# A change to a kernel

A Trainium2 kernel in raw Bass. Each change is traced through the code before it is run; then its result is given, and at the end why.

## The inputs

The reference program's inputs, by name, type and shape:

~~~text
x: float32 [6250, 128]
src: int32 [200000]
dst: int32 [200000]
edge_weight: float32 [200000]
L0_gnn_enc_w1: float32 [16, 4]
L0_gnn_enc_b1: float32 [16]
L0_gnn_enc_w2: float32 [8, 16]
L0_gnn_enc_b2: float32 [8]
L0_gnn_in_w: float32 [128, 128]
L0_gnn_in_b: float32 [128]
L0_gnn_lin_w1: float32 [128, 128]
L0_gnn_att_src1: float32 [8, 16]
L0_gnn_att_dst1: float32 [8, 16]
L0_gnn_att_edge1: float32 [8, 16]
L0_gnn_lin_edge_w1: float32 [128, 8]
L0_gnn_bias1: float32 [128]
L0_gnn_lin_w2: float32 [128, 128]
L0_gnn_att_src2: float32 [8, 16]
L0_gnn_att_dst2: float32 [8, 16]
L0_gnn_att_edge2: float32 [8, 16]
L0_gnn_lin_edge_w2: float32 [128, 8]
L0_gnn_bias2: float32 [128]
L0_gnn_g1: float32 [128]
L0_gnn_bn1: float32 [128]
L0_gnn_g2: float32 [128]
L0_gnn_bn2: float32 [128]
L0_gnn_jk_w: float32 [128, 384]
L0_gnn_jk_b: float32 [128]
L1_gnn_msg_w: float32 [256, 128]
L1_gnn_msg_b: float32 [128]
L1_gnn_msg_g: float32 [128]
L1_gnn_msg_beta: float32 [128]
L1_gnn_upd_w: float32 [256, 128]
L1_gnn_upd_b: float32 [128]
L1_gnn_upd_g: float32 [128]
L1_gnn_upd_beta: float32 [128]
L1_gnn_gate_w: float32 [128, 1]
L1_gnn_gate_b: float32 [1]
~~~

## The kernel

This version passes the check below. Parts that the changes do not touch are left out, as marked.

~~~python
import concourse.bass as bass
from concourse import mybir
from contextlib import ExitStack, contextmanager
P = 128
N, E, F = 6250, 200000, 128
H, C = 8, 16
HID = 16
NB = -(-N // P)
NPAD = NB * P
LAST = N - (NB - 1) * P
TILES = -(-E // P)
G = 4
U = 4
AHEAD = 3
CH = P // H
SLOTS = -(-(TILES + NB - 1) // (CH * 1)) * CH
while SLOTS % (G * U):
    SLOTS += CH
TURNS = SLOTS // (G * U)
SPARE = AHEAD * G
SRC_SPARE = (U + 1) * G
KC = SLOTS // CH
TC = KC * P
SC = -(-SLOTS // P)
EROWS = SLOTS - (NB - 1)
BIG = 1e30
EPS = 1e-5
SLOPE = 0.2
ROW1 = F + F + H + 1
ROW2 = F + H
DCOL1 = F + H + 1
AW = F + H + H + 1
RF_ = max(NB * ROW1, (SLOTS + SPARE) * H)
REGION = -(-RF_ // 64) * 64
fp32, bf16, i32, i16 = mybir.dt.float32, mybir.dt.bfloat16, mybir.dt.int32, mybir.dt.int16
ALU = mybir.AluOpType
ACT = mybir.ActivationFunctionType
AX = mybir.AxisListType
ET = mybir.EngineType
ENGINES = [ET.Pool, ET.Activation, ET.PE, ET.DVE, ET.SP]
class Relay:
    def __init__(self, sem, by=1):
        self.sem, self.by, self.n = sem, by, 0
    def after(self, *engines):
        for e in engines:
            if self.n:
                e.wait_ge(self.sem, self.n)
    def done(self, instruction):
        instruction.then_inc(self.sem, self.by)
        self.n += self.by
    def step(self, engine, emit):
        self.after(engine)
        self.done(emit())
class Build:
    def __init__(self, nc, ctx):
        self.nc, self.ctx, self.sems, self.used = nc, ctx, ctx, []
        self.pool, self.act, self.pe, self.dve, self.sp = nc.gpsimd, nc.scalar, nc.tensor, nc.vector, nc.sync
        self.tick = {e: self.sem("tick_" + n) for n, e in
                     (("pool", self.pool), ("act", self.act), ("pe", self.pe), ("dve", self.dve), ("sp", self.sp))}
        self.arrived = [self.sem(f"rows_arrived{u}") for u in range(U)]
        self.arrived_before = [0] * U
    def sb(self, name, shape, dt=fp32):
        return self.ctx.enter_context(self.nc.sbuf_tensor(name, shape, dt))
    def dram(self, name, shape, dt=fp32):
        return self.nc.dram_tensor(name, shape, dt, kind="Internal").ap()
    @contextmanager
    def phase(self):
        self.used = []
        with ExitStack() as self.sems:
            yield
            self.barrier()
            for s in self.used:
                self.pool.sem_clear(s)
        self.barrier()
    def sem(self, name):
        s = self.sems.enter_context(self.nc.semaphore(name))
        self.used.append(s)
        return s
    def relay(self, name):
        return Relay(self.sem(name))
    def dmas(self, name):
        return Relay(self.sem(name), 16)
    def loop_wait(self, engine, sem, i, per, plus):
        if isinstance(i, int):
            engine.wait_ge(sem, i * per + plus)
        else:
            key = (engine, per, plus)
            if key not in self.turn_values:
                self.turn_values[key] = engine.snap(i * per + plus)
            engine.wait_ge(sem, self.turn_values[key])
        engine.sem_inc(self.tick[engine], 1)
    @contextmanager
    def turns(self):
        with self.nc.Fori(0, TURNS, engines=ENGINES) as i:
            self.turn_values = {}
            yield i
    def barrier(self):
        self.nc.all_engine_barrier()
def table(region, width, at=0):
    return region[:, at:at + NB * width].rearrange("p (b w) -> p b w", w=width)
def rows(dram):
    return dram.rearrange("(b p) w -> p b w", p=P)
def load_weights(K, D):
    nc, pool, pe, dve, sp, act = K.nc, K.pool, K.pe, K.dve, K.sp, K.act
    K.ident = K.sb("ident", [P, P])
    K.iota = K.sb("iota", [P, P])
    K.ones = K.sb("ones", [P, P])
    K.ident_bf = K.sb("ident_bf", [P, P], bf16)
    K.W1 = K.sb("W_node1", [P, F + 2 * H + F])
    K.W2 = K.sb("W_node2", [P, F + 2 * H])
    K.JK = K.sb("W_jk", [P, 3, F])
    K.WM = K.sb("W_msg_upd", [P, 4, F])
# ... lines 113 to 115 left out
    K.vecs = K.sb("vectors", [P, len(names), F])
    K.vec = {n: K.vecs[:, k, :] for k, n in enumerate(names)}
    K.gate_b = K.sb("gate_b", [P, 1])
    K.Wbd = K.sb("enc_w1_diag", [4 * CH, 2, P])
    K.b1rep = K.sb("enc_b1_rep", [P, 1])
    K.Vbd = K.sb("edge_alpha_diag", [P, 2, 2, P])
    K.Vrep = K.sb("edge_alpha_rep", [P, 2, H])
    K.ccol = K.sb("edge_alpha_const_col", [P, 2])
    K.crow = K.sb("edge_alpha_const_row", [P, 2, H])
    R = K.RA
    att = R[:, 0:6 * H].rearrange("p (m h) -> p m h", h=H)
    lin = R[:, 64:64 + 2 * F].rearrange("p (m f) -> p m f", f=F)
    edge = R[:, 320:320 + 2 * H].rearrange("p (m f) -> p m f", f=H)
    encw2 = R[0:H, 340:340 + HID]
    encb2 = R[0:H, 360:361]
    We = R[0:H, 368:368 + 2 * H].rearrange("p (m f) -> p m f", f=H)
    WeR = R[0:H, 400:400 + 2 * P].rearrange("p (m f) -> p m f", f=P)
    b2R = R[0:H, 660:660 + P]
    V = R[0:HID, 800:800 + 2 * H].rearrange("p (m f) -> p m f", f=H)
    made, loads, folded = K.relay("const_made"), K.dmas("weights_in"), K.relay("folded")
    made.done(pool.memset(K.ident[:, :], 0.0))
    made.done(pool.memset(K.ones[:, :], 1.0))
    made.done(pool.iota(K.iota[:, :], [[1, P]], base=0, channel_multiplier=0, allow_small_or_imprecise_dtypes=True))
    made.step(pool, lambda: pool.affine_select(out=K.ident[:, :], in_=K.ident[:, :], compare_op=ALU.not_equal,
                                               fill=1.0, base=0, pattern=[[-1, P]], channel_multiplier=1))
    zeroed = K.relay("diagonals_zeroed")
    zeroed.done(dve.memset(att, 0.0))
    zeroed.done(dve.memset(K.Wbd[:, :, :], 0.0))
    zeroed.done(dve.memset(K.Vbd[:, :, :, :], 0.0))
    zeroed.after(sp, act)
    queue = [sp, act]
    def load(dst, src):
        queue.reverse()
        loads.done(queue[0].dma_start(dst, src))
    for l in (1, 2):
        lw = f"L0_gnn_lin_w{l}"
        load((K.W1 if l == 1 else K.W2)[:, 0:F], D[lw + "_T"])
        load(lin[:, l - 1, :], D[lw])
        load(edge[:, l - 1, :], D[f"L0_gnn_lin_edge_w{l}"])
        for k, what in enumerate(("src", "dst", "edge")):
            for h in range(H):
                load(att[C * h:C * h + C, 3 * (l - 1) + k, h:h + 1],
                     D[f"L0_gnn_att_{what}{l}"][h:h + 1, :].rearrange("a c -> c a"))
    load(K.W1[:, F + 2 * H:], D["L0_gnn_in_w_T"])
    load(K.JK[:, :, :], D["L0_gnn_jk_w_T"].rearrange("(s f) o -> f s o", s=3))
    load(K.WM[:, 0:2, :], D["L1_gnn_msg_w"].rearrange("(s f) o -> f s o", s=2))
    load(K.WM[:, 2:4, :], D["L1_gnn_upd_w"].rearrange("(s f) o -> f s o", s=2))
    for n in names:
        load(K.vec[n], D[n].rearrange("(a f) -> a f", a=1).broadcast_to([P, F]))
    load(K.gate_b[:, :], D["L1_gnn_gate_b"].rearrange("(a f) -> a f", a=1).broadcast_to([P, 1]))
    load(encw2, D["L0_gnn_enc_w2"])
    load(encb2, D["L0_gnn_enc_b2"].rearrange("(a f) -> a f", f=1))
    for c in range(CH):
        q, d = divmod(c, CH // 2)
        load(K.Wbd[4 * c:4 * c + 4, q, HID * d:HID * d + HID], D["L0_gnn_enc_w1_T"])
    for d in range(CH // 2):
        load(K.b1rep[HID * d:HID * d + HID, :], D["L0_gnn_enc_b1"].rearrange("(a f) -> a f", f=1))
    loads.after(pe, dve)
    made.after(pe, dve)
    folded.done(dve.tensor_copy(K.ident_bf[:, :], K.ident[:, :]))
    means = R[:, 700:706]
    folded.done(dve.tensor_reduce(means[:, 0:4], K.WM[:, :, :], AX.X, ALU.add))
    folded.done(dve.tensor_reduce(means[:, 4:5], K.vec["L1_gnn_msg_b"], AX.X, ALU.add))
    folded.done(dve.tensor_reduce(means[:, 5:6], K.vec["L1_gnn_upd_b"], AX.X, ALU.add))
    folded.step(dve, lambda: dve.tensor_scalar(means, means, 1.0 / F, None, ALU.mult))
    folded.step(dve, lambda: dve.tensor_tensor(K.WM[:, :, :], K.WM[:, :, :], means[:, 0:4].unsqueeze(2).broadcast_to([P, 4, F]),
                                               ALU.subtract))
    for k, name in ((4, "L1_gnn_msg_b"), (5, "L1_gnn_upd_b")):
        folded.step(dve, lambda: dve.tensor_tensor(K.vec[name], K.vec[name], means[:, k:k + 1].broadcast_to([P, F]),
                                                   ALU.subtract))
    ps = K.ps
    for l in (0, 1):
        W = (K.W1, K.W2)[l]
        folded.step(pe, lambda: pe.matmul(ps[:, 0, 0:H], lin[:, l, :], att[:, 3 * l, :], start=True, stop=True))
        folded.step(pe, lambda: pe.matmul(ps[:, 1, 0:H], lin[:, l, :], att[:, 3 * l + 1, :], start=True, stop=True))
        folded.step(pe, lambda: pe.matmul(ps[0:H, 2, 0:H], edge[:, l, :], att[:, 3 * l + 2, :], start=True, stop=True))
        folded.step(dve, lambda: dve.tensor_copy(W[:, F:F + 2 * H].rearrange("p (m h) -> p m h", h=H), ps[:, 0:2, 0:H]))
        folded.step(dve, lambda: dve.tensor_copy(We[:, l, :], ps[0:H, 2, 0:H]))
        folded.step(dve, lambda: dve.tensor_copy(
            WeR[:, l, :].rearrange("p (c h) -> p c h", h=H), We[:, l, :].unsqueeze(1).broadcast_to([H, CH, H])))
        folded.step(dve, lambda: dve.tensor_copy(b2R, encb2.broadcast_to([H, P])))
        folded.step(pe, lambda: pe.matmul(ps[0:HID, 3, 0:H], encw2, We[:, l, :], start=True, stop=True))
        folded.step(pe, lambda: pe.matmul(ps[:, 4, 0:1], WeR[:, l, :], encb2, start=True, stop=True))
        folded.step(pe, lambda: pe.matmul(ps[:, 5, 0:H], b2R, We[:, l, :], start=True, stop=True))
        folded.step(dve, lambda: dve.tensor_copy(V[:, l, :], ps[0:HID, 3, 0:H]))
        folded.step(dve, lambda: dve.tensor_copy(K.ccol[:, l:l + 1], ps[:, 4, 0:1]))
        folded.step(dve, lambda: dve.tensor_copy(K.crow[:, l, :], ps[:, 5, 0:H]))
    folded.after(sp, act)
    for l in (0, 1):
        for c in range(CH):
            q, d = divmod(c, CH // 2)
            load(K.Vbd[HID * d:HID * d + HID, l, q, H * c:H * c + H], V[:, l, :])
        for d in range(CH // 2):
            load(K.Vrep[HID * d:HID * d + HID, l, :], V[:, l, :])
    for v in range(AHEAD):
        load(K.spill[SLOTS // G + v, :, :], K.vecs[:, 0:G, :].rearrange("p g f -> p (g f)"))
    loads.after(sp)
def place_edges(K, D):
    nc, pool, pe, dve, sp, act = K.nc, K.pool, K.pe, K.dve, K.sp, K.act
    K.SRC = K.sb("slot_src", [P, SLOTS + SRC_SPARE], i32)
    K.DL = K.sb("slot_local_dst", [P, SLOTS + SRC_SPARE])
    K.KEY = K.sb("slot_key", [P, SLOTS])
    K.WT = K.sb("slot_weight", [P, SLOTS + SPARE])
    K.BLK = K.sb("slot_block", [1, SLOTS + SPARE], i16)
    edge_rows = K.dram("edge_rows", [EROWS, 3, P], i32)
    blk_dram = K.dram("slot_block_dram", [SC * P], i16)
    pad = K.RL[0:EROWS - TILES + 1, 0:3 * P].bitcast(i32).rearrange("p (a e) -> p a e", a=3)
    lasts_i = K.RL[:, 512:512 + SC].bitcast(i32)
    lasts = K.RL[:, 544:544 + SC]
    limits = K.RL[:, 576:576 + NB - 1]
    whole = K.RL[:, 1024:1024 + (NB - 1) * SC].rearrange("p (b c) -> p b c", c=SC)
    below = K.RL[:, 4000:4000 + NB - 1]
# ... lines 228 to 234 left out
    junk = K.RL[:, 4500:4500 + NB - 1]
    erow = K.RF[:, 0:SC * 3 * P].rearrange("p (c a e) -> p c a e", a=3, e=P)
    erow_flat = K.RF[:, 0:SC * 3 * P].rearrange("p (c w) -> p c w", w=3 * P).bitcast(i32)
    SW = SC * P
    srcf = K.RA[:, 0:SW].rearrange("p (c e) -> p c e", e=P)
    dstf = K.RA[:, SW:2 * SW].rearrange("p (c e) -> p c e", e=P)
    local = K.RA[:, 2 * SW:3 * SW].rearrange("p (c e) -> p c e", e=P)
    valid = K.RA[:, 3 * SW:4 * SW].rearrange("p (c e) -> p c e", e=P)
    m, d, g = K.relay("place_steps"), K.dmas("place_dmas"), Relay(K.arrived[0], 16)
    filled = K.relay("pad_filled")
    FT = E // P
    filled.done(pool.memset(lasts_i[:, FT // P:SC], 1 << 23))
# ... lines 247 to 254 left out
    for a, name in enumerate(("src", "dst", "edge_weight")):
        flat = D[name] if name != "edge_weight" else D[name].bitcast(i32)
        d.done(sp.dma_start(edge_rows[0:TILES - 1, a, :], flat[0:full].rearrange("(t e) -> t e", e=P)))
        d.done(act.dma_start(edge_rows[TILES - 1:TILES, a, 0:E - full], flat[full:E].rearrange("(t e) -> t e", t=1)))
# ... lines 259 to 265 left out
    d.done(act.dma_start(edge_rows[TILES:EROWS, :, :], pad[1:EROWS - TILES + 1, :, :]))
    filled.done(pool.iota(sidx, [[P, SC]], base=0, channel_multiplier=1, allow_small_or_imprecise_dtypes=True))
    d.after(dve)
    filled.after(dve)
    m.step(dve, lambda: dve.tensor_copy(lasts, lasts_i))
    m.step(dve, lambda: dve.tensor_scalar(limits, K.iota[:, 1:NB], float(P), None, ALU.mult))
    m.step(dve, lambda: dve.tensor_tensor(whole, lasts.unsqueeze(1).broadcast_to([P, NB - 1, SC]),
                                          limits.unsqueeze(2).broadcast_to([P, NB - 1, SC]), ALU.is_lt))
    m.step(dve, lambda: dve.tensor_reduce(below, whole, AX.X, ALU.add))
    m.step(pe, lambda: pe.matmul(K.ps[:, 0, 0:NB - 1], K.ones[:, :], below, start=True, stop=True))
    m.step(dve, lambda: dve.tensor_tensor(thresh, K.ps[:, 0, 0:NB - 1], K.iota[:, 1:NB], ALU.add))
    for c in range(SC):
# ... lines 278 to 290 left out
        g.done(pool.indirect_dma_start(out=erow_flat[:, c, :], out_offset=None,
                                       in_=edge_rows.rearrange("t a e -> t (a e)"),
                                       in_offset=bass.IndirectOffsetOnAxis(ap=tile_i[:, c:c + 1], axis=0)))
# ... lines 294 to 296 left out
    m.step(dve, lambda: dve.tensor_copy(dstf, erow[:, :, 1, :].bitcast(i32)))
    m.step(dve, lambda: dve.tensor_tensor(local, dstf, blk128.unsqueeze(2).broadcast_to([P, SC, P]), ALU.subtract))
    m.step(dve, lambda: dve.tensor_scalar(valid, local, 0.0, None, ALU.is_ge))
    m.step(dve, lambda: dve.scalar_tensor_tensor(valid, local, float(P), valid, ALU.is_lt, ALU.mult))
# ... lines 301 to 304 left out
    n = 0
    for out, source in ((K.SRC, srcf), (K.DL, local), (K.KEY, dstf), (K.WT, erow[:, :, 2, :])):
        for c0 in range(0, SC, 4):
            cs = range(c0, min(c0 + 4, SC))
            w = min(SLOTS, (cs[-1] + 1) * P) - c0 * P
            m.after(pe)
            for c in cs:
                last = pe.transpose(K.ps[:, n % 8, (c - c0) * P:(c - c0 + 1) * P], source[:, c, :], K.ident[:, :])
            m.done(last)
            m.step(dve, lambda: dve.tensor_copy(out[:, c0 * P:c0 * P + w], K.ps[:, n % 8, 0:w]))
# ... lines 315 to 317 left out
def project(K, name, sources, width, evacuate):
    pe, act, dve = K.pe, K.act, K.dve
    transposed, copied = K.relay(name + "_transposed"), K.relay(name + "_copied")
    multiplied, evacuated = K.relay(name + "_multiplied"), K.relay(name + "_evacuated")
    units = [(b, k) for b in range(NB) for k in range(len(sources))]
    def transpose(q):
        b, k = units[q]
        if q >= 2:
            pe.wait_ge(copied.sem, q - 1)
        transposed.done(pe.transpose(K.ps[:, q % 2, 0:P], sources[k][0][:, b, :], K.ident[:, :]))
        act.wait_ge(transposed.sem, q + 1)
        if q >= 2:
            act.wait_ge(multiplied.sem, q - 1)
        copied.done(act.activation(K.xT[:, q % 2, :], K.ps[:, q % 2, 0:P], ACT.Copy))
    transpose(0)
    for q, (b, k) in enumerate(units):
        if q + 1 < len(units):
            transpose(q + 1)
        pe.wait_ge(copied.sem, q + 1)
        if k == 0 and b >= 2:
            pe.wait_ge(evacuated.sem, b - 1)
        multiplied.done(pe.matmul(K.ps[:, 2 + b % 2, 0:width], K.xT[:, q % 2, :], sources[k][1],
                                  start=k == 0, stop=k == len(sources) - 1))
        if k == len(sources) - 1:
            dve.wait_ge(multiplied.sem, q + 1)
            evacuated.done(evacuate(b, K.ps[:, 2 + b % 2, 0:width]))
def nodes_in(K, D):
    dve, sp, act, pool = K.dve, K.sp, K.act, K.pool
    K.rows1, K.h0, K.h1 = K.dram("rows1", [NPAD, ROW1]), K.dram("h0", [NPAD, F]), K.dram("h1", [NPAD, F])
    K.rows2, K.h2 = K.dram("rows2", [NPAD, ROW2]), K.dram("h2", [NPAD, F])
    K.a_node = K.sb("a_src_a_dst", [P, NB, 2 * H])
    K.by_dst = table(K.RL, DCOL1)
    stage, h0 = table(K.RA, ROW1), table(K.RF, F)
    square = table(K.RF, F)
    s, d = K.relay("nodes_in_steps"), K.dmas("nodes_in_dmas")
    s.done(pool.memset(K.by_dst[:, NB - 1, :], 0.0))
    s.after(sp)
    load_x(K, D, K.by_dst[:, :, 0:F], d)
    d.after(K.pe, dve)
    def evacuate(b, ps):
        dve.tensor_copy(stage[:, b, F:2 * F + H], ps[:, 0:F + H])
        dve.tensor_copy(K.a_node[:, b, :], ps[:, F:F + 2 * H])
        return dve.tensor_tensor(h0[:, b, :], ps[:, F + 2 * H:], K.vec["L0_gnn_in_b"], ALU.add)
    project(K, "in", [(K.by_dst[:, :, 0:F], K.W1[:, :])], F + 2 * H + F, evacuate)
    K.barrier()
    d.done(sp.dma_start(rows(K.h0), h0))
    s.step(dve, lambda: dve.tensor_copy(stage[:, :, 0:F], K.by_dst[:, :, 0:F]))
    s.step(dve, lambda: dve.tensor_copy(K.by_dst[:, :, F:F + H], K.a_node[:, :, H:2 * H]))
    d.after(dve)
    s.step(dve, lambda: dve.tensor_tensor(square, K.by_dst[:, :, 0:F], K.by_dst[:, :, 0:F], ALU.mult))
    s.step(dve, lambda: dve.tensor_reduce(stage[:, :, ROW1 - 1], square, AX.X, ALU.add))
    s.step(dve, lambda: dve.tensor_copy(K.by_dst[:, :, DCOL1 - 1], stage[:, :, ROW1 - 1]))
    s.after(sp)
    d.done(sp.dma_start(rows(K.rows1), stage))
    d.after(sp)
    K.barrier()
def load_x(K, D, out, relay):
    cut = (NB - 1) * P
    relay.done(K.sp.dma_start(out[:, 0:NB - 1, :], D["x"][0:cut, :].rearrange("(b p) w -> p b w", p=P)))
    relay.done(K.sp.dma_start(out[0:LAST, NB - 1, :], D["x"][cut:N, :]))
class Event:
    def __init__(self, K, name):
        self.K, self.sems = K, [K.sem(f"{name}{u}") for u in range(U)]
        for sem in self.sems:
            K.dve.sem_inc(sem, 1)
    def at(self, v):
        return self.sems[v % U]
    def wait(self, engine, i, v):
        self.K.loop_wait(engine, self.at(v), i, 1, v // U + 2)
class DmaEvent:
    def __init__(self, K, sems, each, before):
        self.K, self.sems, self.each, self.before = K, sems, 16 * each, before
    def at(self, v):
        return self.sems[v % U]
    def wait(self, engine, i, v):
        self.K.loop_wait(engine, self.at(v), i, self.each, (v // U + 1) * self.each + self.before[v % U])
def slots_of(i, v):
    return bass.ds(i * (G * U) + v * G, G)
def slot_of(i, v, j):
    return bass.ds(i * (G * U) + (v * G + j), 1)
def fresh_dma_event(K, name, each):
    sems = [K.sem(f"{name}{u}") for u in range(U)]
    for u in range(U):
        for _ in range(each):
            K.sp.dma_start(K.credit[u:u + 1, :], K.ident[0:1, 0:P]).then_inc(sems[u], 16)
            K.sp.wait_ge(sems[u], 16)
    return DmaEvent(K, sems, each, [16 * each] * U)
class Gather:
    def __init__(self, K, name, source, buffer, freed, extra):
        self.K, self.source, self.buffer, self.freed = K, source, buffer, freed
        self.picked = Event(K, name + "_indices_picked")
        self.arrived = DmaEvent(K, K.arrived, G, list(K.arrived_before))
        for u in range(U):
            K.arrived_before[u] += 16 * G * (TURNS + (1 if u < extra else 0))
    def pick(self, i, v):
        self.K.dve.tensor_copy(self.K.slot_index[:, v % U, :], self.K.SRC[:, slots_of(i, v)]
                               ).then_inc(self.picked.at(v), 1)
    def emit(self, i, v):
        K, pool = self.K, self.K.pool
        for event in self.freed:
            event.wait(pool, i, v - U)
        self.picked.wait(pool, i, v)
        for j in range(G):
            pool.indirect_dma_start(out=self.buffer[:, v % U, j, :], out_offset=None, in_=self.source,
                                    in_offset=bass.IndirectOffsetOnAxis(ap=K.slot_index[:, v % U, j:j + 1], axis=0)
                                    ).then_inc(self.arrived.at(v), 16)
class OneHots:
    def __init__(self, K, name, onehot, onehotT, psT, used, weighted=None, scattered=None):
        self.K, self.onehot, self.onehotT, self.psT = K, onehot, onehotT, psT
        self.used, self.weighted, self.scattered = used, weighted, scattered
        self.made, self.transposed, self.out = (Event(K, f"{name}_onehot_{x}") for x in ("made", "transposed", "transposed_out"))
        self.weights_in = Event(K, name + "_onehot_weighted") if weighted is not None else None
    def make(self, i, v):
        K, dve, act = self.K, self.K.dve, self.K.act
        self.transposed.wait(dve, i, v - U)
        if self.weighted is not None:
            self.weights_in.wait(dve, i, v - U)
        dve.tensor_tensor(self.onehot[:, v % U, :, :], K.iota[:, :].unsqueeze(1).broadcast_to([P, G, P]),
                          K.DL[:, slots_of(i, v)].unsqueeze(2).broadcast_to([P, G, P]),
                          ALU.is_equal).then_inc(self.made.at(v), 1)
    def weight(self, i, v):
        K, act = self.K, self.K.act
        self.scattered.wait(act, i, v - U)
        self.made.wait(act, i, v)
        for j in range(G):
            last = act.activation(self.weighted[:, v % U, j, :], self.onehot[:, v % U, j, :], ACT.Copy,
                                  scale=K.WT[:, slot_of(i, v, j)])
        last.then_inc(self.weights_in.at(v), 1)
    def transpose(self, i, v):
        K, pe, act = self.K, self.K.pe, self.K.act
        self.made.wait(pe, i, v)
        self.out.wait(pe, i, v - 2)
        for j in range(G):
            last = pe.transpose(self.psT[v % 2][:, j, :], self.onehot[:, v % U, j, :], K.ident_bf[:, :])
        last.then_inc(self.transposed.at(v), 1)
        self.transposed.wait(act, i, v)
        self.used.wait(act, i, v - U)
        act.activation(self.onehotT[:, v % U, :, :], self.psT[v % 2], ACT.Copy).then_inc(self.out.at(v), 1)
def pieces(region, at, *specs):
    out = []
    for w, dtype in specs:
        cols = U * G * w // (2 if dtype is bf16 else 1)
        v = region[:, at:at + cols]
        v = v.bitcast(bf16) if dtype is bf16 else v
        out.append(v.rearrange("p (u g w) -> p u g w", u=U, g=G))
        at += cols
    assert at <= REGION
    return out
def turn_values(K, kind, entries, most, i, per, visits=U):
    where = slice(0, per * visits) if isinstance(i, int) else bass.ds(i * (per * U), per * visits)
    _, values = K.nc.values_load_multi_w_load_instructions(
        entries[0:1, where], engines=[kind], min_val=0, max_val=most,
        skip_runtime_bounds_check_because="a slot's block counts the 48 block starts passed, one more at most in each slot")
    return lambda v, j: values[v * per + j]
def turn_blocks(K, kind, i, visits=U):
    return turn_values(K, kind, K.BLK, NB - 1, i, G, visits)
def logits_pass(K, layer):
    pe, dve, sp = K.pe, K.dve, K.sp
# ... lines 476 to 497 left out
    with K.turns() as i:
        blocks = turn_blocks(K, ET.PE, i)
        for v in range(U):
# ... lines 501 to 516 left out
            X = psX[v % 2]
# ... lines 518 to 531 left out
def chunked(region, width):
    return region[:, 0:SLOTS * width].rearrange("p (c k w) -> p k c w", k=KC, w=width)
def edge_features(K):
    dve = K.dve
    feat = K.RF[:, 0:SLOTS * 4].rearrange("p (s f) -> p s f", f=4)
    valid = K.RF[:, SLOTS * 4:SLOTS * 5]
    s = K.relay("features")
    s.step(dve, lambda: dve.tensor_scalar(valid, K.DL[:, 0:SLOTS], 0.0, None, ALU.is_ge))
    s.step(dve, lambda: dve.tensor_tensor(feat[:, :, 1], feat[:, :, 2], feat[:, :, 3], ALU.add))
    s.step(dve, lambda: dve.scalar_tensor_tensor(feat[:, :, 1], feat[:, :, 0], -2.0, feat[:, :, 1], ALU.mult, ALU.add))
    s.step(dve, lambda: dve.tensor_tensor(feat, feat, valid.unsqueeze(2).broadcast_to([P, SLOTS, 4]), ALU.mult))
    K.barrier()
def logits(K, layer):
    act, pe, dve, sp, pool = K.act, K.pe, K.dve, K.sp, K.pool
    L = K.RL
# ... lines 547 to 549 left out
    def take(n):
        nonlocal at
        at += n
        return K.RF[:, at - n:at]
    W = 4 * P
# ... lines 555 to 561 left out
    lg_mm, e2_mm, biased, done, e2_out = (K.relay(n + x) for x in ("logit_product", "edge2_product", "biased", "done", "edge2_out"))
# ... lines 563 to 568 left out
        half = (z % 2) * W
# ... lines 570 to 593 left out
        half = (z % 2) * W
# ... lines 595 to 648 left out
def breaks(K, layer):
# ... lines 650 to 670 left out
    cols, R = K.cols, K.rowbuf
# ... lines 672 to 676 left out
    whole, first, last = (R[0:1, k, :, :] for k in range(3))
# ... lines 678 to 680 left out
    M = K.rowbuf2
# ... lines 682 to 690 left out
def rows_of(K, s, moves):
    for col, row, mirrored in moves:
        s.step(K.pe, lambda: K.pe.matmul(K.ps[0:1, 0, 0:P], K.cols[:, col:col + 1], K.ident[:, :], start=True, stop=True))
        source = K.ps[0:1, 0, 0:P].rearrange("a (c h) -> a h c", h=H)
        s.step(K.dve, lambda: K.dve.tensor_copy(K.rowbuf[0:1, row, :, :], source[:, :, ::-1] if mirrored else source))
def columns_of(K, s, moves):
    flat = K.rowflat
    for row, col, mirrored in moves:
        source = K.rowbuf[0:1, row, :, :]
        s.step(K.dve, lambda: K.dve.tensor_copy(flat[0:1, :].rearrange("a (c h) -> a h c", h=H),
                                                source[:, :, ::-1] if mirrored else source))
        s.step(K.pe, lambda: K.pe.matmul(K.ps[:, 1, 0:1], flat[0:1, :], K.ones[0:1, 0:1], start=True, stop=True))
        s.step(K.dve, lambda: K.dve.tensor_copy(K.cols[:, col:col + 1], K.ps[:, 1, 0:1]))
def segment_softmax(K, layer):
    act, pe, dve = K.act, K.pe, K.dve
    n = f"softmax{layer}_"
    s = K.relay(n + "steps")
    L, M, pen, cols, R, Z = K.RL[:, 0:TC], K.RF[:, 0:TC], K.penalty, K.cols, K.rowbuf, K.rowbuf2
    def chain(col_in, z, mirrored, col_out):
        rows_of(K, s, [(col_in, 0, mirrored)])
        flat = lambda r: r.rearrange("a h c -> a (h c)")
        s.step(dve, lambda: dve.tensor_tensor_scan(out=flat(R[0:1, 1, :, :]), data0=flat(Z[0:1, z, :, :]),
                                                   data1=flat(R[0:1, 0, :, :]), initial=-BIG, op0=ALU.add, op1=ALU.max))
        s.step(dve, lambda: dve.memset(R[0:1, 2, :, :], -BIG))
        s.step(dve, lambda: dve.tensor_tensor(R[0:1, 2, :, 1:CH], R[0:1, 1, :, 0:CH - 1], Z[0:1, z + 1, :, 1:CH], ALU.add))
        columns_of(K, s, [(2, col_out, mirrored)])
    def scan(out, data, back, initial):
        if not back:
            return dve.tensor_tensor_scan(out=out, data0=pen, data1=data, initial=initial, op0=ALU.add, op1=ALU.max)
        return dve.tensor_tensor_scan(out=out[:, TC - 2::-1], data0=pen[:, TC - 1:0:-1], data1=data[:, TC - 2::-1],
                                      initial=initial, op0=ALU.add, op1=ALU.max)
# ... lines 722 to 738 left out
    for what, source, out in (("weights", L, chunked(K.RA, H)), ("maxima", M, chunked(K.RL, H))):
# ... lines 740 to 751 left out
class Adder:
    def __init__(self, K, name, acc, psum, scattered, parts, span=1):
        self.K, self.acc, self.psum, self.scattered, self.parts, self.span = K, acc, psum, scattered, parts, span
        self.added = [Event(K, f"{name}_added{j}_") for j in range(parts)]
    def emit(self, i, v, j, block):
        K, dve = self.K, self.K.dve
        if j == 0:
            self.scattered.wait(dve, i, v)
        self.added[j - 1].wait(dve, i, v if j else v - 1)
        row = self.acc[:, bass.ds(block, self.span), :].rearrange("p b w -> p (b w)")
        dve.tensor_tensor(row, row, self.psum(v, j), ALU.add).then_inc(self.added[j].at(v), 1)
def weighted_sum(K, layer):
    pool, act, pe, dve, sp = K.pool, K.act, K.pe, K.dve, K.sp
    acc = K.RF[:, 0:(NB + 1) * AW].rearrange("p (b w) -> p b w", w=AW)
    K.acc = acc[:, 0:NB, :]
# ... lines 767 to 771 left out
    PAIRS = G // 2
# ... lines 773 to 776 left out
    adder = Adder(K, n, acc, psB, scattered, PAIRS, 2)
    init = K.relay(n + "init")
    init.done(dve.memset(acc, 0.0))
    init.done(dve.memset(zero, 0.0))
# ... lines 781 to 788 left out
    def one_hots(i, v, js):
        if js[0] == 0:
            scattered.wait(dve, i, v - U)
        first = i * (G * U) + (v * G + js[0])
        last = dve.tensor_tensor(onehot[:, v % U, js[0]:js[-1] + 1, :],
                                 K.iota[:, :].unsqueeze(1).broadcast_to([P, len(js), P]),
                                 K.DL[:, bass.ds(first, len(js))].unsqueeze(2).broadcast_to([P, len(js), P]), ALU.is_equal)
        if js[-1] == G - 1:
            last.then_inc(made.at(v), 1)
    def prepare(i, v):
        b = v % U
        at = bass.ds(i * U + v, 1) if not isinstance(i, int) else slice(v, v + 1)
        scattered.wait(sp, i, v - U)
        sp.dma_start(rhs[:, b, :, 0:F], K.spill[at, :, :].rearrange("a p (g w) -> (a p) g w", g=G)
# ... lines 803 to 807 left out
        rows_ = rhs[:, b, :, 0:F].rearrange("p g (h c) -> p g h c", c=C)
        pool.tensor_tensor(rows_, rows_, weight[:, slots_of(i, v), :].unsqueeze(3).broadcast_to([P, G, H, C]),
                           ALU.mult).then_inc(weighted.at(v), 1)
    for v in range(AHEAD):
        one_hots(0, v, range(G))
        prepare(0, v)
    with K.turns() as i:
        blocks = turn_values(K, ET.DVE, pair_block, NB - 1, i, PAIRS)
        steps = turn_values(K, ET.PE, pair_step, AW, i, PAIRS)
        for v in range(U):
# ... lines 818 to 820 left out
            for k in range(PAIRS):
                sums = psB(v, k)
                pe.matmul(sums[:, AW:2 * AW], zero[:, 0:P], zero[:, 0:AW], start=True, stop=False, skip_group_check=True)
                pe.matmul(sums[:, 0:AW], onehot[:, v, 2 * k, :], rhs[:, v, 2 * k, :], start=True, stop=False,
                          skip_group_check=True)
                last = pe.matmul(K.ps[:, (v % 2) * PAIRS + k, bass.ds(steps(v, k), AW)], onehot[:, v, 2 * k + 1, :],
                                 rhs[:, v, 2 * k + 1, :], start=False, stop=True, skip_group_check=True)
            last.then_inc(scattered.at(v), 1)
            prepare(i, v + AHEAD)
# ... lines 830 to 834 left out
class Sheet:
    CUTS = [(NB * c // 4, NB * (c + 1) // 4) for c in range(4)]
    def __init__(self, K, name):
        self.K, self.s = K, K.relay(name)
        self.runs = [K.relay(f"{name}_run{c}") for c in range(len(self.CUTS))]
    def after(self, *engines):
        for r in [self.s] + self.runs:
            r.after(*engines)
    def step(self, engine, emit):
        self.after(engine)
        self.s.done(emit())
    def each(self, engine, emit, *operands, last=None):
        for (a, b), run in zip(self.CUTS, self.runs):
            e = last if last is not None and run is self.runs[-1] else engine
            self.s.after(e)
            run.step(e, lambda: emit(e, *(o[:, a:b] for o in operands)))
    def tt(self, out, a, b, op):
        self.each(self.K.dve, lambda e, o, x, y: e.tensor_tensor(o, x, y, op), out, a, b,
                  last=self.K.pool if op in (ALU.add, ALU.subtract, ALU.mult) else None)
    def ts(self, out, a, x, y, op0, op1=None):
        self.each(self.K.dve, lambda e, o, i: e.tensor_scalar(o, i, x, y, op0, op1) if op1 is not None
                  else e.tensor_scalar(o, i, x, None, op0), out, a)
    def stt(self, out, a, x, b, op0, op1):
        self.each(self.K.dve, lambda e, o, i, y: e.scalar_tensor_tensor(o, i, x, y, op0, op1), out, a, b)
    def sum(self, out, a):
        self.each(self.K.dve, lambda e, o, i: e.tensor_reduce(o, i, AX.X, ALU.add), out, a)
    def copy(self, out, a):
        self.each(self.K.dve, lambda e, o, i: e.tensor_copy(o, i), out, a)
    def act(self, out, a, func, **kw):
        self.each(self.K.act, lambda e, o, i: e.activation(o, i, func, **kw), out, a)
    def reciprocal(self, out, a):
        self.each(self.K.dve, lambda e, o, i: e.reciprocal(o, i), out, a)
    def center(self, x, small):
        self.sum(small, x)
        self.ts(small, small, 1.0 / F, None, ALU.mult)
        self.tt(x, x, wide(small), ALU.subtract)
    def scale_rows(self, x, tmp, small, g=None, b=None):
        self.act(tmp, x, ACT.Square)
        self.sum(small, tmp)
        self.ts(small, small, 1.0 / F, EPS, ALU.mult, ALU.add)
        self.act(small, small, ACT.Sqrt)
        self.reciprocal(small, small)
        self.tt(x, x, wide(small), ALU.mult)
        if g is not None:
            self.tt(x, x, by_column(g), ALU.mult)
            self.tt(x, x, by_column(b), ALU.add)
    def layernorm(self, x, tmp, small, g=None, b=None):
        self.center(x, small)
        self.scale_rows(x, tmp, small, g, b)
def wide(small):
    return small.unsqueeze(2).broadcast_to([P, NB, F])
def by_column(vector):
    return vector.unsqueeze(1).broadcast_to([P, NB, F])
def heads(x):
    return x.unsqueeze(3).broadcast_to([P, NB, H, C])
def attention_out(K, layer):
    dve, act, sp, pe, pool = K.dve, K.act, K.sp, K.pe, K.pool
    S, d = Sheet(K, f"attend{layer}"), K.dmas(f"attend{layer}_dma")
    acc = K.acc
    xs, out = table(K.RA, F), table(K.RL, F)
    res, tmp = table(K.RA, F, NB * F), table(K.RL, F, NB * F)
    small = K.RF[:, NB * AW:NB * AW + 6 * NB * H].rearrange("p (k b h) -> p k b h", k=6, h=H)
    self_logit, m_edge, m_all, w_edge, w_self, den = (small[:, k, :, :] for k in range(6))
    row = K.node_small[:, 0, :]
    if layer == 1:
        d.done(sp.dma_start(xs, rows(K.rows1)[:, :, F:2 * F]))
        d.done(sp.dma_start(res, rows(K.h0)))
        hs = K.hidden_total
        S.step(dve, lambda: dve.tensor_reduce(hs[:, 0:2], K.hidden_sums[:, :, :], AX.X, ALU.add))
        S.step(act, lambda: act.activation(hs[:, 2:3], K.b1rep[:, 0:1], ACT.Relu))
        S.step(dve, lambda: dve.tensor_scalar(hs[:, 2:3], hs[:, 2:3], -float(SLOTS * P - E) / CH, None, ALU.mult))
        S.step(dve, lambda: dve.tensor_scalar(hs[:, 3:4], hs[:, 0:1], hs[:, 1:2], None, ALU.add))
        S.step(dve, lambda: dve.tensor_scalar(hs[:, 3:4], hs[:, 3:4], hs[:, 2:3], hs[:, 2:3], ALU.add, ALU.add))
        S.step(dve, lambda: dve.tensor_scalar(hs[:, 3:4], hs[:, 3:4], 1.0 / E, None, ALU.mult))
        S.step(dve, lambda: dve.tensor_copy(K.hidden_mean[:, :], hs[:, 3:4].broadcast_to([P, P])))
        S.step(pe, lambda: pe.matmul(K.ps[:, 0, 0:2 * H], K.hidden_mean[:, :],
                                     K.Vrep[:, :, :].rearrange("p l h -> p (l h)"), start=True, stop=True))
        S.step(dve, lambda: dve.tensor_tensor(K.loop_edge[:, :, :], K.ps[:, 0, 0:2 * H].rearrange("p (l h) -> p l h", h=H),
                                              K.crow[:, :, :], ALU.add))
        S.copy(K.count[:, :], acc[:, :, AW - 1])
    else:
        d.done(sp.dma_start(xs, rows(K.rows2)[:, :, 0:F]))
        d.done(sp.dma_start(res, rows(K.h1)))
    S.tt(self_logit, K.a_node[:, :, 0:H], K.a_node[:, :, H:2 * H], ALU.add)
    S.tt(self_logit, self_logit, K.loop_edge[:, layer - 1, :].unsqueeze(1).broadcast_to([P, NB, H]), ALU.add)
    S.stt(self_logit, self_logit, SLOPE, self_logit, ALU.mult, ALU.max)
    none = K.node_small[:, 1, :]
    S.ts(none, K.count[:, :], 0.5, -BIG, ALU.is_lt, ALU.mult)
    S.tt(m_edge, acc[:, :, F + H:F + 2 * H], none.unsqueeze(2).broadcast_to([P, NB, H]), ALU.add)
    S.tt(m_all, m_edge, self_logit, ALU.max)
    S.tt(w_edge, m_edge, m_all, ALU.subtract)
    S.act(w_edge, w_edge, ACT.Exp)
    S.tt(w_self, self_logit, m_all, ALU.subtract)
    S.act(w_self, w_self, ACT.Exp)
    S.tt(den, acc[:, :, F:F + H], w_edge, ALU.mult)
    S.tt(den, den, w_self, ALU.add)
    S.ts(den, den, 1e-16, None, ALU.add)
    S.reciprocal(den, den)
    S.tt(w_edge, w_edge, den, ALU.mult)
    S.tt(w_self, w_self, den, ALU.mult)
    by_head = lambda t: t.rearrange("p b (h c) -> p b h c", c=C)
    S.tt(by_head(out), by_head(acc[:, :, 0:F]), heads(w_edge), ALU.mult)
    d.after(dve, pool)
    S.tt(by_head(xs), by_head(xs), heads(w_self), ALU.mult)
    S.tt(out, out, xs, ALU.add)
    S.tt(out, out, by_column(K.vec[f"L0_gnn_bias{layer}"]), ALU.add)
    S.act(tmp, out, ACT.Relu, scale=-1.0)
    S.act(tmp, tmp, ACT.Exp, scale=-1.0)
    S.act(out, out, ACT.Relu)
    S.stt(out, tmp, -1.0, out, ALU.add, ALU.add)
    S.tt(out, out, res, ALU.add)
    S.layernorm(out, tmp, row, K.vec[f"L0_gnn_g{layer}"], K.vec[f"L0_gnn_bn{layer}"])
    K.barrier()
    d.done(sp.dma_start(rows(K.h1 if layer == 1 else K.h2), out))
    if layer == 1:
        stage = table(K.RF, ROW2)
        def evacuate(b, ps):
            dve.tensor_copy(stage[:, b, :], ps[:, 0:ROW2])
            return dve.tensor_copy(K.a_node[:, b, :], ps[:, F:F + 2 * H])
        project(K, "second", [(out, K.W2[:, :])], F + 2 * H, evacuate)
        K.barrier()
        d.done(sp.dma_start(rows(K.rows2), stage))
        d.after(sp, pool)
        K.barrier()
        K.by_dst = table(K.RL, H)
        S.copy(K.by_dst, K.a_node[:, :, H:2 * H])
    d.after(sp)
    K.barrier()
def jump(K, D):
    dve, sp, pe, act, pool = K.dve, K.sp, K.pe, K.act, K.pool
    K.x1, K.prow = K.dram("x1", [NPAD, F]), K.dram("msg_rows", [NPAD, 3 * F], bf16)
    h0, h1 = table(K.RA, F), table(K.RA, F, NB * F)
    h2, x1 = table(K.RL, F), table(K.RL, F, NB * F)
    xin, tmp = table(K.RF, F), table(K.RF, F, NB * F)
    row = K.node_small[:, 0, :]
    S, d = Sheet(K, "jump"), K.dmas("jump_dma")
    S.step(K.pool, lambda: K.pool.memset(xin[:, NB - 1, :], 0.0))
    S.after(sp)
    for t, source in ((h0, K.h0), (h1, K.h1), (h2, K.h2)):
        d.done(sp.dma_start(t, rows(source)))
    load_x(K, D, xin, d)
    d.after(pe, dve, pool)
    project(K, "jk", [(h0, K.JK[:, 0, :]), (h1, K.JK[:, 1, :]), (h2, K.JK[:, 2, :])], F,
            lambda b, ps: dve.tensor_tensor(x1[:, b, :], ps, xin[:, b, :], ALU.add))
    K.barrier()
    S.tt(x1, x1, by_column(K.vec["L0_gnn_jk_b"]), ALU.add)
    S.layernorm(x1, tmp, row)
    K.barrier()
    d.done(sp.dma_start(rows(K.x1), x1))
    pt, qt = table(K.RA, F), table(K.RL, F)
    def evacuate(b, ps):
        dve.tensor_copy(pt[:, b, :], ps[:, 0:F])
        return dve.tensor_tensor(qt[:, b, :], ps[:, F:2 * F], K.vec["L1_gnn_msg_b"], ALU.add)
    project(K, "msg", [(x1, K.WM[:, 0:2, :].rearrange("p s o -> p (s o)"))], 2 * F, evacuate)
    K.barrier()
    parts = K.RF[:, 0:NB * 3 * F // 2].bitcast(bf16).rearrange("p (b k f) -> p b k f", k=3, f=F)
    for part in range(3):
        S.copy(parts[:, :, part, :], pt)
        if part < 2:
            S.tt(pt, pt, parts[:, :, part, :], ALU.subtract)
    S.after(sp)
    d.done(sp.dma_start(rows(K.prow), parts.rearrange("p b k f -> p b (k f)")))
    d.after(sp)
    K.by_dst = qt
    K.barrier()
def message_pass(K):
    pool, act, pe, dve = K.pool, K.act, K.pe, K.dve
    MW = F + 1
    K.acc = table(K.RF, MW)
    rowbuf, onehot, onehotW, onehotT, rhs = pieces(K.RA, 0, (3 * F, bf16), (P, bf16), (P, None), (P, None), (MW, None))
    (junk,) = pieces(K.RL, NB * F, (F, bf16))
# ... lines 1006 to 1015 left out
    adder = Adder(K, "message", K.acc, lambda v, j: psB[:, j, 0:MW], scattered, G)
    init = K.relay("message_init")
    init.done(dve.memset(K.acc, 0.0))
    init.done(dve.memset(rhs[:, :, :, F:MW], 1.0))
# ... lines 1020 to 1022 left out
    def sums(i, v, blocks):
# ... lines 1024 to 1028 left out
        for j in range(G):
            pe.matmul(psH[b][:, j, :], onehotT[:, b, j, :],
                      K.by_dst[:, bass.ds(blocks(v, j), 1), :].rearrange("p b w -> p (b w)"), start=True, stop=False)
            for part in range(3):
                last = pe.matmul(psH[b][:, j, :], K.ident_bf[:, :], rowbuf[:, b, j, part * F:(part + 1) * F],
# ... lines 1034 to 1042 left out
    def scales(i, v, between):
# ... lines 1044 to 1055 left out
        scaled.wait(dve, i, v)
        dve.tensor_tensor(rhs[:, b, :, 0:F], rhs[:, b, :, 0:F], minus_beta.unsqueeze(1).broadcast_to([P, G, F]),
                          ALU.max).then_inc(ready.at(v), 1)
    for v in range(U):
# ... lines 1060 to 1069 left out
    with K.turns() as i:
        blocks_pe, blocks_dve = turn_blocks(K, ET.PE, i, U + 2), turn_blocks(K, ET.DVE, i)
        for v in range(U):
# ... lines 1073 to 1078 left out
            for j in range(G):
                last = pe.matmul(psB[:, j, 0:MW], onehotW[:, v, j, :], rhs[:, v, j, :], start=True, stop=True)
            last.then_inc(scattered.at(v), 1)
            ones.weight(i, v + AHEAD)
# ... lines 1083 to 1085 left out
def update(K, D, out):
    dve, sp, pe, act, pool = K.dve, K.sp, K.pe, K.act, K.pool
    acc = K.acc
    x1, msg = table(K.RA, F), table(K.RA, F, NB * F)
    new, tmp = table(K.RL, F), table(K.RL, F, NB * F)
    S, d = Sheet(K, "update"), K.dmas("update_dma")
    row, gate = K.node_small[:, 0, :], K.node_small[:, 1, :]
    d.done(sp.dma_start(x1, rows(K.x1)))
    S.tt(msg, by_column(K.vec["L1_gnn_msg_beta"]), wide(acc[:, :, F]), ALU.mult)
    S.tt(msg, msg, acc[:, :, 0:F], ALU.add)
# ... lines 1096 to 1109 left out
    S.act(gate, gate, ACT.Sigmoid, bias=K.gate_b[:, 0:1])
# ... lines 1111 to 1117 left out
    cut = (NB - 1) * P
# ... lines 1119 to 1121 left out
def graph_layers(nc, D, out, probe=None):
    with ExitStack() as ctx:
        K = Build(nc, ctx)
        K.RA, K.RL, K.RF = (K.sb("region_" + n, [P, REGION]) for n in "ALF")
        K.ps = ctx.enter_context(nc.psum_tensor("psum", [P, 8, 512], fp32))
        K.xT = K.sb("block_transposed", [P, 2, P])
        K.slot_index = K.sb("slot_index", [P, U, G], i32)
        K.dots = K.sb("dots", [P, U, G])
        K.node_small = K.sb("node_small", [P, 2, NB])
        K.count = K.sb("edge_count", [P, NB])
        K.hidden_sums = K.sb("hidden_sums", [P, 2, -(-KC // 4)])
        K.hidden_total = K.sb("hidden_total", [P, 4])
        K.hidden_mean = K.sb("hidden_mean", [P, P])
        K.loop_edge = K.sb("loop_edge", [P, 2, H])
        K.cols = K.sb("chunk_columns", [P, 8])
        K.rowbuf = K.RA[0:1, 10240:10240 + 7 * P].rearrange("a (k h c) -> a k h c", h=H, c=CH)
        K.rowbuf2 = K.RA[0:1, 11264:11264 + 4 * P].rearrange("a (k h c) -> a k h c", h=H, c=CH)
        K.rowflat = K.RA[0:1, 12288:12288 + P]
        K.penalty = K.RA[:, 0:-(-TC // 2)].bitcast(bf16)[:, 0:TC]
        K.spill = K.dram("xs_by_slot", [SLOTS // G + AHEAD, P, G * F])
        K.edge2 = K.dram("edge_alpha2", [P, TC])
        K.credit = K.dram("credit", [U, P])
        def run(stage, *args):
            with K.phase():
                stage(K, *args)
        run(load_weights, D)
        run(place_edges, D)
        run(nodes_in, D)
        for layer in (1, 2):
            run(logits_pass, layer)
            if layer == 1:
                run(edge_features)
            run(logits, layer)
            run(breaks, layer)
            run(segment_softmax, layer)
            run(weighted_sum, layer)
            run(attention_out, layer)
        run(jump, D)
        run(message_pass)
        run(update, D, out)
def kernel(**inputs):
    import numpy as _np
    import concourse.bacc as _bacc
    from concourse import mybir as _mybir
    from concourse.bass_utils import run_bass_kernel_spmd as _run
    given = {k: _np.asarray(v) for k, v in inputs.items()}
    for k in ("L0_gnn_lin_w1", "L0_gnn_lin_w2", "L0_gnn_in_w", "L0_gnn_jk_w", "L0_gnn_enc_w1"):
        given[k + "_T"] = given[k].T
    given["gate_w_row"] = given["L1_gnn_gate_w"].reshape(-1)
    unused = ("L0_gnn_in_w", "L0_gnn_jk_w", "L0_gnn_enc_w1", "L1_gnn_gate_w")
    nc = _bacc.Bacc("TRN2", target_bir_lowering=False, num_devices=1)
    arrays, D = {}, {}
    for name, a in given.items():
        if name in unused:
            continue
        a = _np.ascontiguousarray(a)
        arrays["in_" + name] = a
        D[name] = nc.dram_tensor("in_" + name, a.shape, _mybir.dt.from_np(a.dtype), kind="ExternalInput").ap()
    out = nc.dram_tensor("out_0", (N, F), _mybir.dt.float32, kind="ExternalOutput").ap()
    graph_layers(nc, D, out)
    r = _run(nc, [arrays], core_ids=[0])
    return r.results[0]["out_0"]
~~~

## The check

Each version is built for the chip and then run in the instruction-level simulator with its race detector on. The run must end, and the outputs must be finite and agree with the reference within bounds. A version can fail by a data race, a semaphore race, a deadlock, NaN or inf, wrong values, a read of memory that it has not written, or a refusal by the build. The simulator fills memory that was never written with NaN and refuses most reads of bytes that still belong to an earlier tile.

## Change 1, to the kernel above

~~~diff
--- before.py
+++ after.py
@@ -131,18 +131,17 @@
     We = R[0:H, 368:368 + 2 * H].rearrange("p (m f) -> p m f", f=H)
     WeR = R[0:H, 400:400 + 2 * P].rearrange("p (m f) -> p m f", f=P)
     b2R = R[0:H, 660:660 + P]
-    V = R[0:HID, 800:800 + 2 * H].rearrange("p (m f) -> p m f", f=H)
+    V = R[0:HID, 800:800 + 2 * H]
+    att_col = R[:, 820:826]
+    w1_rep = R[0:4 * CH, 830:830 + HID]
+    group, group4 = R[:, 850:850 + H], R[0:4 * CH, 860:860 + CH]
+    spread = R[0:HID, 880:880 + P]
     made, loads, folded = K.relay("const_made"), K.dmas("weights_in"), K.relay("folded")
     made.done(pool.memset(K.ident[:, :], 0.0))
     made.done(pool.memset(K.ones[:, :], 1.0))
     made.done(pool.iota(K.iota[:, :], [[1, P]], base=0, channel_multiplier=0, allow_small_or_imprecise_dtypes=True))
     made.step(pool, lambda: pool.affine_select(out=K.ident[:, :], in_=K.ident[:, :], compare_op=ALU.not_equal,
                                                fill=1.0, base=0, pattern=[[-1, P]], channel_multiplier=1))
-    zeroed = K.relay("diagonals_zeroed")
-    zeroed.done(dve.memset(att, 0.0))
-    zeroed.done(dve.memset(K.Wbd[:, :, :], 0.0))
-    zeroed.done(dve.memset(K.Vbd[:, :, :, :], 0.0))
-    zeroed.after(sp, act)
     queue = [sp, act]
     def load(dst, src):
         queue.reverse()
@@ -153,9 +152,7 @@
         load(lin[:, l - 1, :], D[lw])
         load(edge[:, l - 1, :], D[f"L0_gnn_lin_edge_w{l}"])
         for k, what in enumerate(("src", "dst", "edge")):
-            for h in range(H):
-                load(att[C * h:C * h + C, 3 * (l - 1) + k, h:h + 1],
-                     D[f"L0_gnn_att_{what}{l}"][h:h + 1, :].rearrange("a c -> c a"))
+            load(att_col[:, 3 * (l - 1) + k:3 * (l - 1) + k + 1], D[f"L0_gnn_att_{what}{l}"].rearrange("h (c a) -> (h c) a", a=1))
     load(K.W1[:, F + 2 * H:], D["L0_gnn_in_w_T"])
     load(K.JK[:, :, :], D["L0_gnn_jk_w_T"].rearrange("(s f) o -> f s o", s=3))
     load(K.WM[:, 0:2, :], D["L1_gnn_msg_w"].rearrange("(s f) o -> f s o", s=2))
@@ -166,13 +163,23 @@
     load(encw2, D["L0_gnn_enc_w2"])
     load(encb2, D["L0_gnn_enc_b2"].rearrange("(a f) -> a f", f=1))
     for c in range(CH):
-        q, d = divmod(c, CH // 2)
-        load(K.Wbd[4 * c:4 * c + 4, q, HID * d:HID * d + HID], D["L0_gnn_enc_w1_T"])
+        load(w1_rep[4 * c:4 * c + 4, :], D["L0_gnn_enc_w1_T"])
     for d in range(CH // 2):
         load(K.b1rep[HID * d:HID * d + HID, :], D["L0_gnn_enc_b1"].rearrange("(a f) -> a f", f=1))
     loads.after(pe, dve)
     made.after(pe, dve)
     folded.done(dve.tensor_copy(K.ident_bf[:, :], K.ident[:, :]))
+    eye = K.ident[:, :].rearrange("p (h c) -> p h c", c=C)
+    folded.done(dve.tensor_reduce(group, eye, AX.X, ALU.add))
+    folded.done(dve.tensor_reduce(group4, K.ident[0:4 * CH, 0:4 * CH].rearrange("p (c f) -> p c f", f=4), AX.X, ALU.add))
+    folded.done(dve.tensor_copy(spread.rearrange("p (d k) -> p d k", k=HID),
+                                K.ident[0:HID, 0:HID].unsqueeze(1).broadcast_to([HID, CH // 2, HID])))
+    folded.done(dve.memset(K.Vbd[:, :, :, :], 0.0))
+    folded.step(dve, lambda: dve.tensor_tensor(att, group.unsqueeze(1).broadcast_to([P, 6, H]),
+                                               att_col.unsqueeze(2).broadcast_to([P, 6, H]), ALU.mult))
+    folded.step(dve, lambda: dve.tensor_tensor(
+        K.Wbd[:, :, :].rearrange("p q (d o) -> p (q d) o", o=HID), group4.unsqueeze(2).broadcast_to([4 * CH, CH, HID]),
+        w1_rep.unsqueeze(1).broadcast_to([4 * CH, CH, HID]), ALU.mult))
     means = R[:, 700:706]
     folded.done(dve.tensor_reduce(means[:, 0:4], K.WM[:, :, :], AX.X, ALU.add))
     folded.done(dve.tensor_reduce(means[:, 4:5], K.vec["L1_gnn_msg_b"], AX.X, ALU.add))
@@ -197,16 +204,16 @@
         folded.step(pe, lambda: pe.matmul(ps[0:HID, 3, 0:H], encw2, We[:, l, :], start=True, stop=True))
         folded.step(pe, lambda: pe.matmul(ps[:, 4, 0:1], WeR[:, l, :], encb2, start=True, stop=True))
         folded.step(pe, lambda: pe.matmul(ps[:, 5, 0:H], b2R, We[:, l, :], start=True, stop=True))
-        folded.step(dve, lambda: dve.tensor_copy(V[:, l, :], ps[0:HID, 3, 0:H]))
+        folded.step(dve, lambda: dve.tensor_copy(V[:, l * H:l * H + H], ps[0:HID, 3, 0:H]))
         folded.step(dve, lambda: dve.tensor_copy(K.ccol[:, l:l + 1], ps[:, 4, 0:1]))
         folded.step(dve, lambda: dve.tensor_copy(K.crow[:, l, :], ps[:, 5, 0:H]))
-    folded.after(sp, act)
+    folded.step(pe, lambda: pe.matmul(ps[:, 6, 0:2 * H], spread, V, start=True, stop=True))
+    folded.step(dve, lambda: dve.tensor_copy(K.Vrep[:, :, :], ps[:, 6, 0:2 * H].rearrange("p (l h) -> p l h", h=H)))
     for l in (0, 1):
-        for c in range(CH):
-            q, d = divmod(c, CH // 2)
-            load(K.Vbd[HID * d:HID * d + HID, l, q, H * c:H * c + H], V[:, l, :])
-        for d in range(CH // 2):
-            load(K.Vrep[HID * d:HID * d + HID, l, :], V[:, l, :])
+        for q in (0, 1):
+            half = K.Vbd[:, l, q, q * (P // 2):(q + 1) * (P // 2)].rearrange("p (d h) -> p d h", h=H)
+            folded.step(dve, lambda: dve.tensor_tensor(half, group.unsqueeze(2).broadcast_to([P, CH // 2, H]),
+                                                       K.Vrep[:, l, :].unsqueeze(1).broadcast_to([P, CH // 2, H]), ALU.mult))
     for v in range(AHEAD):
         load(K.spill[SLOTS // G + v, :, :], K.vecs[:, 0:G, :].rearrange("p g f -> p (g f)"))
     loads.after(sp)
@@ -344,7 +351,7 @@
 def nodes_in(K, D):
     dve, sp, act, pool = K.dve, K.sp, K.act, K.pool
     K.rows1, K.h0, K.h1 = K.dram("rows1", [NPAD, ROW1]), K.dram("h0", [NPAD, F]), K.dram("h1", [NPAD, F])
-    K.rows2, K.h2 = K.dram("rows2", [NPAD, ROW2]), K.dram("h2", [NPAD, F])
+    K.rows2 = K.dram("rows2", [NPAD, ROW2])
     K.a_node = K.sb("a_src_a_dst", [P, NB, 2 * H])
     K.by_dst = table(K.RL, DCOL1)
     stage, h0 = table(K.RA, ROW1), table(K.RF, F)
@@ -887,7 +894,7 @@
     return vector.unsqueeze(1).broadcast_to([P, NB, F])
 def heads(x):
     return x.unsqueeze(3).broadcast_to([P, NB, H, C])
-def attention_out(K, layer):
+def attention_out(K, layer, D):
     dve, act, sp, pe, pool = K.dve, K.act, K.sp, K.pe, K.pool
     S, d = Sheet(K, f"attend{layer}"), K.dmas(f"attend{layer}_dma")
     acc = K.acc
@@ -937,6 +944,12 @@
     d.after(dve, pool)
     S.tt(by_head(xs), by_head(xs), heads(w_self), ALU.mult)
     S.tt(out, out, xs, ALU.add)
+    if layer == 2:
+        x = table(K.RF, F)
+        S.step(pool, lambda: pool.memset(x[:, NB - 1, :], 0.0))
+        S.after(sp)
+        d.done(sp.dma_start(xs, rows(K.h0)))
+        load_x(K, D, x, d)
     S.tt(out, out, by_column(K.vec[f"L0_gnn_bias{layer}"]), ALU.add)
     S.act(tmp, out, ACT.Relu, scale=-1.0)
     S.act(tmp, tmp, ACT.Exp, scale=-1.0)
@@ -945,8 +958,8 @@
     S.tt(out, out, res, ALU.add)
     S.layernorm(out, tmp, row, K.vec[f"L0_gnn_g{layer}"], K.vec[f"L0_gnn_bn{layer}"])
     K.barrier()
-    d.done(sp.dma_start(rows(K.h1 if layer == 1 else K.h2), out))
     if layer == 1:
+        d.done(sp.dma_start(rows(K.h1), out))
         stage = table(K.RF, ROW2)
         def evacuate(b, ps):
             dve.tensor_copy(stage[:, b, :], ps[:, 0:ROW2])
@@ -960,7 +973,7 @@
         S.copy(K.by_dst, K.a_node[:, :, H:2 * H])
     d.after(sp)
     K.barrier()
-def jump(K, D):
+def jump(K):
     dve, sp, pe, act, pool = K.dve, K.sp, K.pe, K.act, K.pool
     K.x1, K.prow = K.dram("x1", [NPAD, F]), K.dram("msg_rows", [NPAD, 3 * F], bf16)
     h0, h1 = table(K.RA, F), table(K.RA, F, NB * F)
@@ -968,12 +981,6 @@
     xin, tmp = table(K.RF, F), table(K.RF, F, NB * F)
     row = K.node_small[:, 0, :]
     S, d = Sheet(K, "jump"), K.dmas("jump_dma")
-    S.step(K.pool, lambda: K.pool.memset(xin[:, NB - 1, :], 0.0))
-    S.after(sp)
-    for t, source in ((h0, K.h0), (h1, K.h1), (h2, K.h2)):
-        d.done(sp.dma_start(t, rows(source)))
-    load_x(K, D, xin, d)
-    d.after(pe, dve, pool)
     project(K, "jk", [(h0, K.JK[:, 0, :]), (h1, K.JK[:, 1, :]), (h2, K.JK[:, 2, :])], F,
             lambda b, ps: dve.tensor_tensor(x1[:, b, :], ps, xin[:, b, :], ALU.add))
     K.barrier()
@@ -1155,8 +1162,8 @@
             run(breaks, layer)
             run(segment_softmax, layer)
             run(weighted_sum, layer)
-            run(attention_out, layer)
-        run(jump, D)
+            run(attention_out, layer, D)
+        run(jump)
         run(message_pass)
         run(update, D, out)
 def kernel(**inputs):
~~~

### Trace

1. Hunks in order.
 a. `V` becomes flat `[16, 16]` at RA columns 800:816. New RA areas: `att_col` 820:826, `w1_rep` 830:846, `group` 850:858, `group4` 860:876, `spread` 880:1008. The `zeroed` relay with its three memsets and `zeroed.after(sp, act)` goes.
 b. Attention vectors are loaded as one column each.
 c. `K.Wbd` is fed from `w1_rep`; new DVE instructions build `group`, `group4`, `spread`, `att`, `Wbd` and zero `Vbd`.
 d. `V` evacuation is reindexed; `folded.after(sp, act)` goes; a matmul into bank 6 fills `Vrep`; DVE products fill `Vbd`. The spill loads remain.
 e. `K.h2` goes; `attention_out` takes `D`, and in layer 2 loads `xs` from `h0` and `x` into RF; the layer 2 store is dropped.
 f. `jump` loses its loads, memset and waits.

2. Do the RA areas overlap? `att` 0:48, `lin` 64:320, `edge` 320:336, `encw2` 340:356, `encb2` 360, `We` 368:384, `WeR` 400:656, `b2R` 660:788, `V` 800:816, then the new ones up to 1008. `means` 700:706 lies within `b2R`, but `means` is finished with by the `folded.step` subtractions before `b2R` is first written in the layer loop. No overlap in time.

3. Are the new values right? `eye` groups 128 columns as 8 by 16, so `group[p,h]` is 1 exactly where p//16 = h. `att[p,m,h] = group[p,h]*att_col[p,m]`; the load `"h (c a) -> (h c) a"` puts entry (h,c) on partition 16h+c. This gives the old block column. `group4[p,c]` is 1 where p//4 = c, for p < 64. The `Wbd` view merges q (stride 128) and d (stride 16, count 8), giving 16 groups of 16; c = 0 lands at q=0,d=0, c = 9 at q=1,d=1, c = 15 at q=1,d=7, as in the old `divmod`. Values match.

4. Does the `Vrep` product agree? `spread[k, 16d+j]` is 1 where j = k; the matmul gives out[p, :] = V[p%16, :], 16 columns of one bank. `V[:, l*H:l*H+H]` is 0:8 then 8:16, and the evacuation view `(l h)` matches. For `Vbd`, q=0 takes columns 0:64 and q=1 takes 64:128; within a half, d=0 is columns 0:8. The old column was H*c = 64q+8d. These agree, and the other halves are zeroed by `folded.done(dve.memset(K.Vbd...))`, which every later `folded.step` waits for.

5. Are the DVE inputs in place? `loads.after(pe, dve)` and `made.after(pe, dve)` precede all of the new instructions, and the `made` wait shows `ident` complete. The reductions use `done`, and the `att` product uses `step`, which waits for the full count so far. The `Wbd` product and the later matmuls are steps too. `ps` bank 6 is written by a step and read by the next one. This chain is closed.

6. Which waits left with the removed lines? `zeroed.after(sp, act)` ordered memsets before loads into `att`, `Wbd` and `Vbd`; no load targets these any more, so that loss is harmless. `folded.after(sp, act)` guarded the `Vbd` and `Vrep` loads, now gone, but also stood before this surviving line:
 `load(K.spill[SLOTS // G + v, :, :], K.vecs[:, 0:G, :].rearrange("p g f -> p (g f)"))`.
 It reads the first four vectors of `K.vecs`.

7. Who writes those bytes? `for n in names: load(K.vec[n], ...)`, with `K.vec` slices of `K.vecs`. Each is a DMA issued on `sp` or `act` alternately. `load` itself is `queue.reverse()` and `loads.done(queue[0].dma_start(dst, src))`: it waits for nothing. In the old code sp and act waited for the full `folded` count, and DVE had passed `loads.after` before any `folded` increment, so the vector loads had landed transitively.

8. Does any other wait on sp or act stand between? In the printed new code, `made.after(pe, dve)` and `loads.after(pe, dve)` name only pe and dve; the `folded.step` calls name pe and dve; `loads.after(sp)` comes after the spill loads. The left-out lines 113 to 115 sit before the `K.vecs` allocation and before `loads` exists, so they cannot hold such a wait. Thus sp and act run straight from the weight loads to the three spill loads.

9. Could queue order save it? Take v = 0: the spill load reads four vectors, and consecutive vector loads went to alternating queues, so two of the four were issued from the other engine. For those no order exists at all. For the other two, the Trainium skill's DMA page states that a DMA reading what an earlier DMA writes can see stale data even on the same engine and queue, and that the completion semaphore is the ordering. Nothing waits on it. This is an unordered DMA write against DMA read of `K.vecs` for v = 0, 1 and 2.

10. A second pair is possible: DVE subtracts into `K.vec["L1_gnn_msg_b"]` and `K.vec["L1_gnn_upd_b"]`. Whether either lies in the first four depends on the left-out `names`; this is not needed for the finding. Reading unwritten bytes into the spill is also possible, but follows from the same missing order.

11. Layer 2 of `attention_out`: `x` spans RF 0:6272, inside `acc` (0:7105), and below `small` at 7105. The last `acc` read is the `by_head(out)` product, before `S.step(pool, ...)`, which waits for every run. `S.after(sp)` then holds both loads until `S.tt(out, out, xs)` has ended, so `xs` may be overwritten. Closed.

12. `jump` operands: `h0` is the same bytes as `xs`, `h1` as `res` (loaded from `K.h1` and only read), `h2` as `out` after the layernorm, `xin` as `x`. `x1` replaces `tmp`. The final `d.after(sp)` and `K.barrier()`, then the phase barriers, order the loads before `project`. No remaining use of `K.h2` is printed.

13. Ranking: the unguarded spill loads come in the first phase and lack order on every schedule; the arithmetic and the later hunks close. The forecast is a data race on `K.vecs` between the vector loads and the spill loads, reported by the race detector.

Verdict before the run: it fails with a data race (chance of passing: 4 in 100).

### Result

The version failed with a data race.

~~~text
RaceCondition: Single-core race (core 0)
READ(vectors) without proper synchronization with prior op WRITE(vectors) that updates weights_in to 272, but this READ only waited on weights_in >= 0. Both are SDMA packets (numbered per (queue, engine) ring, over the whole run, in the order their producers registered them): prior is packets on HWDGE queue of SP (qSPDynamicHW) engines 0,1,2,3,4,5,6,7,8,9,10,11,12,13,14,15 (#8 on engine 0); current is packets on HWDGE queue of SP (qSPDynamicHW) engines 0,1,2,3,4,5,6,7,8,9,10,11,12,13,14,15 (#29 on engine 0): same ring (engine 0), but no packet from #8 up to (not including) #29 carries DMB, and [cut]
Prior Instruction I-73 :  SP DMACopy out=[dt.float32@vectors_set+128:[[1920, 128], [1, 128]]] in=[dt.float32@in_L0_gnn_g1_set:[[0, 128], [1, 128]]] queue=qSPDynamicHW mode=Copy oob_is_err=True cce_op=AluOpType.bypass single_packet=False ant_dge_precooked=True  update:S[weights_in]+=16
Current Instruction I-203 :  SP DMACopy out=[dt.float32@xs_by_slot_set+26542080:[[512, 128], [1, 512]]] in=[dt.float32@vectors_set:[[1920, 128], [1, 512]]] queue=qSPDynamicHW mode=Copy oob_is_err=True cce_op=AluOpType.bypass single_packet=False ant_dge_precooked=True  update:S[weights_in]+=16
~~~

## Trying a fix

Steps 6 to 9 found this: I-203, the v = 1 spill load (row 405), reads `K.vecs` while I-73 writes g1; the printed message is cut. A repair can order both issuers behind the loads; `folded.after(sp, act)` also covers step 10's DVE writes.

~~~diff
--- before.py
+++ after.py
@@ -215,4 +215,5 @@
             folded.step(dve, lambda: dve.tensor_tensor(half, group.unsqueeze(2).broadcast_to([P, CH // 2, H]),
                                                        K.Vrep[:, l, :].unsqueeze(1).broadcast_to([P, CH // 2, H]), ALU.mult))
+    folded.after(sp, act)
     for v in range(AHEAD):
         load(K.spill[SLOTS // G + v, :, :], K.vecs[:, 0:G, :].rearrange("p g f -> p (g f)"))
~~~

Both issuers wait for every `folded` increment. DVE and PE raise those only after the full `weights_in` wait, so vector loads and bias subtractions end before the spill reads, and the spill increments come after the earlier waits. No cycle arises, since no folding step needs a spill load. The main risk is a second fault in the later hunks, such as the early loads in `attention_out`, but their printed waits and barriers close, so passing is likely. Chance of passing: 90 in 100.

The patched version passed the check.

The run confirms that the restored wait removes the reported race and that nothing else stops the check; the patched version was not run on a chip. It cures the fault: the source bytes are final before the spill reads. It gives up any overlap of the spill loads with the folding. The same line directly after the two bias subtractions would cover `K.vecs` too and wait for fewer folding steps; that placement was not run. The later hunks passed only together, so none is proven alone.

## Why change 1 failed

The deciding rule is the Trainium skill's DMA page: one engine and queue do not order a DMA that reads what an earlier one writes; only the completion semaphore does.

Before the change, `folded.after(sp, act)` gave that order: DVE passes `loads.after(pe, dve)` before any `folded` increment, so the full count implies that the vectors landed.

On a chip the read can be stale. Those spare rows appear to feed only `prepare` calls running past the last slot, whose matmuls are not issued in the printed lines; with part of `weighted_sum` left out, harm to the output is unclear (not run).

The trace in hindsight. The forecast of the trace was right, and steps 6 to 9 decided it. Step 9's "Nothing waits on it" is false as worded: `loads.after(pe, dve)` waits on that semaphore before the folds and `loads.after(sp)` after the spill loads; what is missing is a wait on sp and act before the spill loads. The message confirms the same-queue case for v = 1. Step 10's doubt, whether the two subtracted biases lie among the first four vectors, stays open, since `names` is left out; the patched version orders that pair as well.

To carry over. When a change deletes a group of DMA loads together with the wait in front of them, check each DMA that stays below: whether that wait was also what ordered its source bytes after earlier DMA writes, even on the same queue.
